# A change to a kernel

A Trainium2 kernel in raw Bass. Each change is traced through the code before it is run; then its result is given, and at the end why.

## The inputs

From the reference program:

~~~python
kernel_name = 'mk_sandwich_d2_jaxref_r8_f634f7'
~~~

The reference program's inputs, by name, type and shape:

~~~text
L0_attn_x: float32 [2, 512, 256]
L0_attn_rms_w: float32 [256]
L0_attn_wq: float32 [256, 256]
L0_attn_bq: float32 [256]
L0_attn_wk: float32 [256, 256]
L0_attn_bk: float32 [256]
L0_attn_wv: float32 [256, 256]
L0_attn_bv: float32 [256]
L0_attn_wo: float32 [256, 256]
L0_attn_bo: float32 [256]
L0_ffn_router_w: float32 [8, 256]
L0_ffn_down_w: float32 [8, 16, 256]
L0_ffn_up_w: float32 [8, 256, 16]
L1_attn_wq: float32 [256, 256]
L1_attn_wk: float32 [256, 256]
L1_attn_wv: float32 [256, 256]
L1_attn_wo: float32 [256, 256]
L1_attn_lq1: float32 [32]
L1_attn_lk1: float32 [32]
L1_attn_lq2: float32 [32]
L1_attn_lk2: float32 [32]
L1_ffn_router_w: float32 [256, 64]
L1_ffn_router_bias: float32 [64]
L1_ffn_wg: float32 [64, 256, 64]
L1_ffn_wu: float32 [64, 256, 64]
L1_ffn_wd: float32 [64, 64, 256]
L1_ffn_swg: float32 [2, 256, 256]
L1_ffn_swu: float32 [2, 256, 256]
L1_ffn_swd: float32 [2, 256, 256]
~~~

## The kernel

This version passes the check below. Parts that the changes do not touch are left out, as marked.

~~~python
import math
from contextlib import ExitStack
import numpy as np
import concourse.bass as bass
from concourse import mybir
P = 128
B, S, D = 2, 512, 256
TOK = B * S
NT = TOK // P
TB = S // P
KT = D // P
HEADS0, HD0 = 16, 16
ROT = HD0 // 2
MAPS = 16
HEADS1, HD1 = 8, 32
HH = HD1 // 2
E0, I0 = 8, 16
E1, F1, TOPK1 = 64, 64, 4
SH, HS = 2, 256
# ... lines 20 to 23 left out
SLOT = (32, 64)
DH = (ROT, HH)
GROUPS = (4, 8)
# ... lines 27 to 42 stand in the diff
        H = sb("H", [P, NT, D])
        XN = sb("XN", [P, NT, D])
        XT = sb("XT", [P, B, KT, S])
        XTall = XT[:, :, :, :]
        QK = sb("QK", [P, 2, 2 * D])
        RA = sb("RA", [P, 2 * D])
        RB = sb("RB", [P, 2 * D])
        QP0 = sb("QP0", [P, B, TB, 2 * D])
# ... lines 51 to 66 stand in the diff
        wo_sb = sb("wo_sb", [P, KT, D])
        bqkv_sb = sb("bqkv_sb", [P, 3 * D])
        bo_sb = sb("bo_sb", [P, D])
        rms_sb = sb("rms_sb", [P, KT])
        wrd_sb = sb("wrd_sb", [P, KT, E0 + E0 * I0])
        up_sb = sb("up_sb", [P, D])
# ... lines 73 to 75 left out
        rb_sb = sb("rb_sb", [P, E1])
        iota_f = sb("iota_f", [P, E1])
# ... lines 78 to 85 left out
        rs1 = sb("rs1", [P, 2, 32])
        den = sb("den", [P, HEADS0])
# ... lines 88 to 107 stand in the diff
        s_ld = sem("s_ld")
        s_x = sem("s_x")
# ... lines 110 to 112 left out
        s_dv = sem("s_dv")
        s_ac = sem("s_ac")
        s_pool = sem("s_pool")
# ... lines 116 to 120 left out
        s_xn = sem("s_xn")
# ... lines 122 to 137 left out
        s_pv = sem("s_pv")
# ... lines 139 to 142 left out
        s_ont = sem("s_ont")
        s_wo = sem("s_wo")
# ... lines 145 to 152 stand in the diff
        s_aw = sem("s_aw")
        s_awps = sem("s_awps")
# ... lines 155 to 157 left out
        s_lamd = sem("s_lamd")
        s_lame = sem("s_lame")
# ... lines 160 to 176 stand in the diff
        def slot(l, m):
            per = P // SLOT[l]
# ... lines 179 to 187 left out
        def split_parts(dv, did, settle, qp, kp, rq, rk, d):
# ... lines 189 to 193 left out
            did(dv.tensor_tensor(qp[:, :, 2 * d:3 * d], rq, qp[:, :, 0:d], ALU.subtract))
            did(dv.tensor_tensor(kp[:, :, d:2 * d], rk, kp[:, :, 0:d], ALU.subtract), s_pad)
        @block.sync
# ... lines 197 to 203 stand in the diff
            sp.dma_start(bqkv_sb[:, :], bqkv0.partition_broadcast(P)).then_inc(s_w0, 16)
            sp.dma_start(rope_sb[:, :, :, :], rope).then_inc(s_w0, 16)
            sp.dma_start(bo_sb[:, :], bo0.partition_broadcast(P)).then_inc(s_w0, 16)
            sp.dma_start(wo_sb[:, :, :], wo0.rearrange("(k p) n -> p k n", p=P)).then_inc(s_w0, 16)
            sp.dma_start(wrd_sb[:, :, :], wrd0.rearrange("(k p) n -> p k n", p=P)).then_inc(s_w0, 16)
            sp.dma_start(up_sb[:, :], up0).then_inc(s_w0, 16)
            sp.dma_start(lv_sb[:, :, :].rearrange("p a c -> p (a c)"), lvec.partition_broadcast(P)).then_inc(s_ld, 16)
            sp.dma_start(r1_sb[:, :, :], router1.rearrange("(k p) n -> p k n", p=P)).then_inc(s_ld, 16)
            sp.dma_start(rb_sb[:, :], rbias1.partition_broadcast(P)).then_inc(s_ld, 16)
            sp.wait_ge(s_qkv, NT)
# ... lines 214 to 240 stand in the diff
            sp.dma_start(out[S:TOK, :].rearrange("(t p) d -> p t d", p=P), X[:, TB:NT, :]).then_inc(s_out, 16)
            sp.wait_ge(s_out, 32)
        @block.gpsimd
# ... lines 244 to 249 stand in the diff
                pe.wait_ge(s_xn, 2 * k + b + 1)
                for kt in range(KT):
                    for i in range(TB):
                        mm = pe.transpose(bank(2 * b + kt)[:, i * P:(i + 1) * P],
                                          XN[:, b * TB + i, kt * P:(kt + 1) * P], ident[:, :])
                mm.then_inc(s_xtps, 1)
            def project(l, b, i):
# ... lines 257 to 262 left out
                for kt in range(KT):
                    mm = pe.matmul(bank(6 + i % 2)[:, 0:D], XT[:, b, kt, i * P:(i + 1) * P],
                                   wq_sb[:, kt, 2 * D:3 * D], start=(kt == 0), stop=(kt == KT - 1))
                mm.then_inc(s_qkv, 1)
            def turn_padded(l, b, i):
                c = b * TB + i
                pe.wait_ge(s_pad, l * NT + c + 1)
                for n, (q, g0) in enumerate(tunits(l)):
# ... lines 271 to 280 left out
                    mm.then_inc(s_tps, 1)
# ... lines 282 to 323 left out
            def weigh1(b, q):
# ... lines 325 to 328 left out
                G = q // 2
                for j in range(TB):
# ... lines 331 to 334 left out
                    for k in range(4):
                        pr = PR[:, (base + k) % PSLOTS, PCOL[j]:PCOL[j] + S - j * P]
                        mm = pe.matmul(bank(7)[32 * k:32 * k + 32, j * P:S], ones32[:, :], pr,
                                       start=(j == 0), stop=(j == TB - 1), tile_position=(0, 32 * k))
                mm.then_inc(s_pv, 1)
# ... lines 340 to 345 left out
            def scores_n(l, b, n):
# ... lines 347 to 350 left out
                g, row = slot(l, m)
                o = bank(3 * (n % 2), 3)
                for j in (0, 1, 3, 2):
# ... lines 354 to 357 left out
                    mm = pe.matmul(blk[:, 0:P], identb[:, :], masksb[:, 0, :], start=False, stop=True)
                mm.then_inc(s_sc, 1)
            def out_proj(l, b, i, lhs):
                c = b * TB + i
                if c >= 2:
                    pe.wait_ge((s_woe, s_woe1)[l], c - 1)
                for kt in range(KT):
# ... lines 365 to 371 stand in the diff
                turn_tokens(0, b)
            for b in range(B):
                prepare(0, b)
            for b in range(B):
                pe.wait_ge(s_tev, tcount(0, B - 1, TB - 1))
                pe.wait_ge(s_qkve, NT)
# ... lines 378 to 389 left out
                for i in range(TB):
# ... lines 391 to 393 left out
                    for g in range(4):
                        mm = pe.transpose(bank(i % 2)[:, g * P:(g + 1) * P], OT[:, g, i * P:(i + 1) * P], ident[:, :])
                    mm.then_inc(s_otps, 1)
# ... lines 397 to 402 left out
                    mm.then_inc(s_ontps, 1)
# ... lines 404 to 408 left out
            for b in range(B):
# ... lines 410 to 418 left out
                mm.then_inc(s_rd, 1)
            for b in range(B):
# ... lines 421 to 423 left out
                mm.then_inc(s_awps, 1)
                pe.wait_ge(s_awt, b + 1)
                for i in range(TB):
                    mm = pe.matmul(bank(4 + 2 * b + i // 2)[:, i % 2 * D:(i % 2 + 1) * D], RA[:, i * P:(i + 1) * P],
                                   up_sb[:, :], start=True, stop=True)
                mm.then_inc(s_up, 1)
# ... lines 430 to 436 left out
            pe.wait_ge(s_qkve1, NT)
# ... lines 438 to 445 left out
            pe.wait_ge(s_woe1, NT)
            for b in range(B):
                turn_tokens(3, b)
            for b in range(B):
                pe.wait_ge(s_xt, 6 + b + 1)
                for i in range(TB):
                    for kt in range(KT):
# ... lines 453 to 503 stand in the diff
            counts = {}
            def did(ins, s=None):
                s = s or s_ac
                ins.then_inc(s, 1)
                counts[id(s)] = counts.get(id(s), 0) + 1
                last[:] = [s, counts[id(s)]]
            def settle():
                sc.wait_ge(last[0], last[1])
# ... lines 512 to 519 left out
            def store_xt(k, b):
                sc.wait_ge(s_xtps, 2 * k + b + 1)
                for kt in range(KT):
                    ins = sc.activation(XT[:, b, kt, :], bank(2 * b + kt), ACT.Copy,
# ... lines 524 to 531 left out
            def exps(l, b):
                for n in range(MAPS):
                    c = (2 * l + b) * MAPS + n
                    sc.wait_ge(s_sc, c + 1)
                    if c >= PSLOTS:
                        sc.wait_ge(s_pv, (c - PSLOTS) // 4 + 1)
# ... lines 538 to 582 left out
            for b in range(B):
                for i in range(TB):
                    c = b * TB + i
                    sc.wait_ge(s_qkv, NT + c + 1)
                    if c >= 2:
                        sc.wait_ge(s_pad, NT + c - 1)
# ... lines 589 to 595 left out
            for b in range(B):
                for i in range(TB):
                    c = b * TB + i
                    sc.wait_ge(s_wo, NT + c + 1)
# ... lines 600 to 604 left out
            for b in range(B):
                store_xt(3, b)
# ... lines 607 to 631 stand in the diff
        def _(dv):
            last = [None, 0]
            counts = {}
            def did(ins, s=None):
                s = s or s_dv
                ins.then_inc(s, 1)
                counts[id(s)] = counts.get(id(s), 0) + 1
                last[:] = [s, counts[id(s)]]
            def settle():
                dv.wait_ge(last[0], last[1])
# ... lines 642 to 654 left out
            def add_norm(k, b):
                normalise(k, b, H, H)
                settle()
                t = slice(b * TB, (b + 1) * TB)
                did(dv.tensor_tensor(X[:, t, :], X[:, t, :], H[:, t, :], ALU.add))
# ... lines 660 to 669 stand in the diff
            did(dv.memset(KP0[:, :, :], 0.0))
            did(dv.memset(VA[:, :, :, :], 0.0))
# ... lines 672 to 766 left out
            def choose(b, E, k, lg, bias):
                src = lgs[:, :, 0:E]
                did(dv.tensor_reduce(red[:, 0:TB], lg, AX.X, ALU.max))
                if bias is not None:
                    did(dv.tensor_tensor(src, lg, bias, ALU.add))
                else:
                    did(dv.tensor_copy(src, lg))
                settle()
                did(dv.tensor_tensor(shl[:, :, 0:E], lg, red[:, 0:TB].unsqueeze(2).broadcast_to([P, TB, E]), ALU.subtract))
                for i in range(TB):
                    did(dv.max(top[:, i, :], lgs[:, i, 0:E]))
                settle()
                for i in range(TB):
                    did(dv.max_index(idx[:, i, :], top[:, i, :], lgs[:, i, 0:E]))
                settle()
                did(dv.tensor_copy(idxf[:, :, :], idx[:, :, :]))
                for n in range(k):
                    settle()
                    did(dv.tensor_tensor((oh if n == 0 else oh2)[:, :, 0:E], bc(iota_f[:, 0:E], TB),
                                         idxf[:, :, n].unsqueeze(2).broadcast_to([P, TB, E]), ALU.is_equal))
                    if n:
                        settle()
                        did(dv.tensor_tensor(oh[:, :, 0:E], oh[:, :, 0:E], oh2[:, :, 0:E], ALU.add))
# ... lines 790 to 827 left out
            for b in range(B):
                for i in range(TB):
# ... lines 830 to 839 left out
                    if c >= 2:
                        dv.wait_ge(s_tps, 2 * NT + 4 * (c - 1))
# ... lines 842 to 844 left out
            for b in range(B):
                for q in range(4):
                    dv.wait_ge(s_pv, 8 + b * 4 + q + 1)
                    G, half = q // 2, q % 2
# ... lines 849 to 861 left out
            for b in range(B):
                add_norm(5, b)
                stats(6, b, X)
# ... lines 865 to 907 stand in the diff
            for b in range(B):
                normalise(7, b, H, H)
                settle()
# ... lines 911 to 917 stand in the diff
    ang = (np.arange(S, dtype=np.float32)[:, None] * freqs[None, :]).astype(np.float64)
    cos, sin = np.cos(ang), np.sin(ang)
    even = (np.arange(ROT) % 2 == 0)[None, :]
    rope = np.stack([np.where(even, cos, sin), np.where(even, -sin, cos), cos, sin], axis=1).astype(np.float32)
    rope = np.ascontiguousarray(rope.reshape(TB, P, 4, ROT).transpose(1, 0, 2, 3))
# ... lines 923 to 939 stand in the diff
        "wqkv0": c(np.concatenate([a["L0_attn_wq"], a["L0_attn_wk"], a["L0_attn_wv"]], axis=1)),
        "bqkv0": c(np.concatenate([a["L0_attn_bq"], a["L0_attn_bk"], a["L0_attn_bv"]])),
        "wo0": c(a["L0_attn_wo"]), "bo0": c(a["L0_attn_bo"]),
        "wrd0": c(np.concatenate([a["L0_ffn_router_w"].T, a["L0_ffn_down_w"].reshape(E0 * I0, D).T], axis=1)),
        "up0": c(a["L0_ffn_up_w"].transpose(0, 2, 1).reshape(E0 * I0, D)),
        "wqkv1": c(np.concatenate([a["L1_attn_wq"].T, a["L1_attn_wk"].T, a["L1_attn_wv"].T], axis=1)),
# ... lines 946 to 952 stand in the diff
    from concourse.bass_utils import run_bass_kernel_spmd
    arrays = {**layouts({k: np.asarray(v) for k, v in inputs.items()}), **constants()}
# ... lines 955 to 961 stand in the diff
~~~

## The check

Each version is built for the chip and then run in the instruction-level simulator with its race detector on. The run must end, and the outputs must be finite and agree with the reference within bounds. A version can fail by a data race, a semaphore race, a deadlock, NaN or inf, wrong values, a read of memory that it has not written, or a refusal by the build. The simulator fills memory that was never written with NaN and refuses most reads of bytes that still belong to an earlier tile.

## Change 1, to the kernel above

~~~diff
--- before.py
+++ after.py
@@ -27,16 +27,23 @@
 PCOL = [0, 512, 1024, 896]
 PW = 1280
 PSLOTS = 6
-PAIRS = E1 // 2 + SH * HS // P
-RING = 4
-def build(nc, x, rms_w, wqkv0, bqkv0, wo0, bo0, wrd0, up0, wqkv1, wo1, lvec, router1, rbias1, wmoe,
-          rope, ident_in, mask_in, out, comb_dram):
-    f32, f32r, bf16, u32 = mybir.dt.float32, mybir.dt.float32r, mybir.dt.bfloat16, mybir.dt.uint32
+NSB = SH * HS // P
+NTILE = -(-(TOK * TOPK1 + E1 * (P - 1)) // P // 8) * 8
+U = 8
+LAG_GU, LAG_TA, LAG_D = 1, 3, 5
+NBODY = NTILE // U
+MAGIC = 12582912.0
+def build(nc, x, rms_w, wqkv0, bqkv0, wo0, bo0, wrd0, up0, wqkv1, wo1, lvec, router1, rbias1, wgu1, wd1,
+          wsgu, wsd, rope, ident_in, mask_in, before_in, out, h_dram, y_dram):
+    f32, f32r, bf16, f16 = mybir.dt.float32, mybir.dt.float32r, mybir.dt.bfloat16, mybir.dt.float16
+    u32, i32 = mybir.dt.uint32, mybir.dt.int32
     ALU, ACT, AX = mybir.AluOpType, mybir.ActivationFunctionType, mybir.AxisListType
     ctx = ExitStack()
     with ctx:
         def sb(name, shape, dt=f32):
             return ctx.enter_context(nc.sbuf_tensor(name, shape, dt))
+        def at(name, offset, shape, dt):
+            return nc.alloc_sbuf_tensor_at(name, shape, dt, offset=offset)
         def sem(name):
             return ctx.enter_context(nc.semaphore(name))
         X = sb("X", [P, NT, D])
@@ -51,16 +58,19 @@
         KP0 = sb("KP0", [P, 2, 2 * D])
         QKP1 = QP0[:, :, :, :].rearrange("p b t c -> p b (t c)").rearrange(
             "p r (a c) -> p r a c", a=2)
-        QT = sb("QT", [P, B, 8, S], f32r)
-        KTr = sb("KTr", [P, B, 8, S], f32r)
+        arena = sb("arena", [P, 3 * 8192])
+        base = nc.lookup_mloc(arena).addr
+        QT = at("QT", base, [P, B, 8, S], f32r)
+        KTr = at("KTr", base + 4 * 8192, [P, B, 8, S], f32r)
+        PR = at("PR", base + 8 * 8192, [P, PSLOTS, PW], f32)
+        WGU = arena[:, 0:E1 * KT * P]
+        WD = arena[:, E1 * KT * P:E1 * KT * P + E1 // 2 * D]
         VA = sb("VA", [P, NT, HEADS0, 32])
         V1 = VA[:, :, :, :].rearrange("p t h c -> p t (h c)")[:, :, 0:D]
-        PR = sb("PR", [P, PSLOTS, PW])
         OT = sb("OT", [P, 4, S])
         ones32 = sb("ones32", [P, 32])
         ident = sb("ident", [P, P])
         identb = sb("identb", [P, P], bf16)
-        masks = sb("masks", [P, 2, P])
         masksb = sb("masksb", [P, 2, P], bf16)
         rope_sb = sb("rope_sb", [P, TB, 4, ROT])
         wq_sb = sb("wq_sb", [P, KT, 3 * D])
@@ -88,20 +98,56 @@
         lgs = sb("lgs", [P, TB, E1])
         shl = sb("shl", [P, TB, E1])
         exl = sb("exl", [P, TB, E1])
-        oh = sb("oh", [P, TB, E1])
-        oh2 = sb("oh2", [P, TB, E1])
+        oh = sb("oh", [P, TB, E0])
+        oh2 = sb("oh2", [P, TB, E0])
         top = sb("top", [P, TB, 8])
         idx = sb("idx", [P, TB, 8], u32)
         idxf = sb("idxf", [P, TB, 8])
         red = sb("red", [P, 2 * TB])
         eps_sb = sb("eps_sb", [P, 2])
         NA, NB = RA, RB
-        ringW = PR[:, 0:3, :].rearrange("p a c -> p (a c)")[:, 0:RING * 768].rearrange(
-            "p (r c) -> p r c", r=RING)
-        combB = QP0[:, :, :, :].rearrange("p b t c -> p (b t c)").rearrange("p (r c) -> p r c", r=4)
-        act = OT[:, 0:2, :]
-        act2 = OT[:, 2:4, :]
-        combT = QK[:, :, :].rearrange("p a c -> p (a c)")
+        q0 = QP0[:, :, :, :].rearrange("p b t c -> p (b t c)")
+        XG = q0[:, 0:U * D].rearrange("p (r c) -> p r c", r=U)
+        XGT = q0[:, U * D:U * D + 4 * D].rearrange("p (r c) -> p r c", r=4)
+        Y = q0[:, U * D + 4 * D:U * D + 8 * D].rearrange("p (r c) -> p r c", r=4)
+        kf = KP0[:, :, :].rearrange("p r c -> p (r c)")
+        A = kf[:, 0:4 * P].rearrange("p (r c) -> p r c", r=4)
+        AT = kf[:, 4 * P:8 * P].rearrange("p (r c) -> p r c", r=4)
+        SG = up_sb[:, :].rearrange("p (r c) -> p r c", r=4)
+        vf = VA[:, :, :, :].rearrange("p t h c -> p (t h c)")
+        OH = vf[:, 0:NT * TOPK1 * E1].rearrange("p (t k e) -> p t k e", t=NT, k=TOPK1)
+        PRD = vf[:, NT * TOPK1 * E1:2 * NT * TOPK1 * E1].rearrange("p (t k e) -> p t k e", t=NT, k=TOPK1)
+        NC = NT * TOPK1
+        LO1 = vf[:, NC * E1:2 * NC * E1].bitcast(f16).rearrange("p (n c) -> p n c", n=NC)
+        HI1 = wq_sb[:, :, :].rearrange("p k c -> p (k c)").bitcast(f16).rearrange(
+            "p (n c) -> p n c", n=NC)
+        WSGU = H[:, :, :].rearrange("p t c -> p (t c)").rearrange("p (n c) -> p n c", n=NSB)
+        WSD = QK[:, :, :].rearrange("p a c -> p (a c)").rearrange("p (n c) -> p n c", n=NSB)
+        SACT = [OT[:, 2 * (n % 2):2 * (n % 2) + 2, :].rearrange("p a c -> p (a c)") if n < 2 else
+                XN[:, 4 * (n % 2):4 * (n % 2) + 4, :].rearrange("p a c -> p (a c)") for n in range(NSB)]
+        MKF = RA[:, :].rearrange("p (t e) -> p t e", e=E1)
+        MK = sb("MK", [P, NT, E1], bf16)
+        before = sb("before", [P, P], bf16)
+        onesb = sb("onesb", [P, P], bf16)
+        ones64 = sb("ones64", [P, E1])
+        iota16 = sb("iota16", [P, P], f16)
+        iotaf = RA[:, P:2 * P]
+        tokid = sb("tokid", [P, NT])
+        tile_no = sb("tile_no", [P, 1])
+        tcnt = bqkv_sb[:, 0:4 * E1].rearrange("p (a e) -> p a e", a=4)
+        slotf = sb("slotf", [P, NC])
+        hi = sb("hi", [P, NC])
+        lo = sb("lo", [P, NC])
+        wk = sb("wk", [P, NC])
+        wsum = sb("wsum", [P, 2 * NT])
+        slotu = sb("slotu", [P, NC], u32)
+        tok_of = sb("tok_of", [P, NTILE], u32)
+        ecol = sb("ecol", [P, 2])
+        ediag = sb("ediag", [P, P], bf16)
+        erow = bqkv_sb[:, 4 * E1:4 * E1 + 2 * NTILE].rearrange("p (a t) -> p a t", a=2)
+        odd = sb("odd", [P, 2, NTILE])
+        TABG = sb("TABG", [1, NTILE + 2 * U], i32)
+        TABW = sb("TABW", [1, NTILE + 2 * U], i32)
         PSUM = ctx.enter_context(nc.psum_tensor("PSUM", [P, 8, 512], f32))
         def bank(n, k=1):
             return PSUM[:, n:n + k, :].rearrange("p a c -> p (a c)")
@@ -145,8 +191,6 @@
         s_woe = sem("s_woe")
         s_qkve1 = sem("s_qkve1")
         s_woe1 = sem("s_woe1")
-        s_ones = sem("s_ones")
-        s_g1 = sem("s_g1")
         s_rd = sem("s_rd")
         s_lmax = sem("s_lmax")
         s_ex = sem("s_ex")
@@ -160,17 +204,34 @@
         s_rt = sem("s_rt")
         s_rte = sem("s_rte")
         s_rex = sem("s_rex")
-        s_comb = sem("s_comb")
-        s_cps = sem("s_cps")
-        s_cT = sem("s_cT")
-        s_cd = sem("s_cd")
-        s_wr = [sem(f"s_wr{r}") for r in range(RING)]
+        s_oh = sem("s_oh")
+        s_rank = sem("s_rank")
+        s_ediag = sem("s_ediag")
+        s_eps = sem("s_eps")
+        s_hot = sem("s_hot")
+        s_tok = sem("s_tok")
+        s_idx = sem("s_idx")
+        s_hd = sem("s_hd")
+        s_wgu = sem("s_wgu")
+        s_wd = sem("s_wd")
+        s_ws = sem("s_ws")
         s_gu = sem("s_gu")
         s_sg = sem("s_sg")
         s_gt = sem("s_gt")
-        s_dn = sem("s_dn")
-        s_yT = sem("s_yT")
-        s_yps = sem("s_yps")
+        s_gx = [sem(f"s_gx{r}") for r in range(U)]
+        s_tx = sem("s_tx")
+        s_xe = sem("s_xe")
+        s_gup = sem("s_gup")
+        s_sgs = sem("s_sgs")
+        s_a = sem("s_a")
+        s_ta = sem("s_ta")
+        s_ate = sem("s_ate")
+        s_d = sem("s_d")
+        s_ye = sem("s_ye")
+        s_st = [sem(f"s_st{r}") for r in range(4)]
+        s_yg = [sem(f"s_yg{r}") for r in range(U)]
+        s_sd = sem("s_sd")
+        s_mx = sem("s_mx")
         s_fin = sem("s_fin")
         s_out = sem("s_out")
         block = ctx.enter_context(nc.Block())
@@ -197,7 +258,8 @@
         def _(sp):
             sp.dma_start(X[:, 0:TB, :], x[0:S, :].rearrange("(t p) d -> p t d", p=P)).then_inc(s_x, 16)
             sp.dma_start(ident[:, :], ident_in).then_inc(s_ld, 16)
-            sp.dma_start(masks[:, :, :], mask_in).then_inc(s_ld, 16)
+            sp.dma_start(RB[:, 0:2 * P].rearrange("p (a c) -> p a c", a=2), mask_in).then_inc(s_ld, 16)
+            sp.dma_start(RA[:, 0:P], before_in).then_inc(s_ld, 16)
             sp.dma_start(X[:, TB:NT, :], x[S:TOK, :].rearrange("(t p) d -> p t d", p=P)).then_inc(s_x, 16)
             sp.dma_start(rms_sb[:, :], rms_w).then_inc(s_w0, 16)
             sp.dma_start(wq_sb[:, :, :], wqkv0.rearrange("(k p) n -> p k n", p=P)).then_inc(s_w0, 16)
@@ -214,27 +276,27 @@
             sp.dma_start(wq_sb[:, :, :], wqkv1.rearrange("(k p) n -> p k n", p=P)).then_inc(s_w1, 16)
             sp.wait_ge(s_wo, NT)
             sp.dma_start(wo_sb[:, :, :], wo1.rearrange("(k p) n -> p k n", p=P)).then_inc(s_w1o, 16)
-            sp.wait_ge(s_cT, 2)
-            sp.wait_ge(s_ones, 1)
-            sp.dma_start(comb_dram[0:E1, :], combT[0:E1, :]).then_inc(s_cd, 16)
-            sp.dma_start(comb_dram[E1:2 * PAIRS, :], H[0:2 * PAIRS - E1, 0:4, :].rearrange("p t c -> p (t c)")).then_inc(s_cd, 16)
-            sp.wait_ge(s_cd, 32)
-            wblk = wmoe.rearrange("(a r) p c -> a r p c", r=RING)
-            cblk = comb_dram.rearrange("(a r h) t -> a r h t", r=RING, h=2)
-            def load(it, r, first):
-                if not first:
-                    sp.wait_ge(s_dn, 2 * RING * it + 2 * (r - RING + 1))
-                at = it if first else bass.ds(it, 1)
-                w = wblk[at, r] if first else wblk[at, r].rearrange("a p c -> p (a c)")
-                sp.dma_start(ringW[:, r, :], w).then_inc(s_wr[r], 16)
-                for h in range(2):
-                    row = cblk[at, r, h] if first else cblk[at, r, h].rearrange("a t -> (a t)")
-                    sp.dma_start(combB[64 * h:64 * h + 64, r, :], row.partition_broadcast(64)).then_inc(s_wr[r], 16)
-            for r in range(RING):
-                load(0, r, True)
-            with sp.Fori(1, PAIRS // RING) as it:
-                for r in range(RING):
-                    load(it, r, False)
+            sp.wait_ge(s_pv, 16)
+            for n in range(4):
+                e = slice(16 * n, 16 * (n + 1))
+                sp.dma_start(WGU[:, n * 4096:(n + 1) * 4096].rearrange("p (e c) -> p e c", e=16),
+                             wgu1[e, :, :].rearrange("e p c -> p e c")).then_inc(s_wgu, 16)
+            sp.wait_ge(s_xn, 7)
+            sp.dma_start(h_dram[0:S, :].rearrange("(t p) d -> p t d", p=P), XN[:, 0:TB, :]).then_inc(s_hd, 16)
+            sp.wait_ge(s_xn, 8)
+            sp.dma_start(WSGU, wsgu.rearrange("n p c -> p n c")).then_inc(s_ws, 16)
+            sp.dma_start(WSD, wsd.rearrange("n p c -> p n c")).then_inc(s_ws, 16)
+            sp.dma_start(h_dram[S:TOK, :].rearrange("(t p) d -> p t d", p=P), XN[:, TB:NT, :]).then_inc(s_hd, 16)
+            for n in range(2):
+                sp.dma_start(WD[:, n * 4096:(n + 1) * 4096].rearrange("p (e c) -> p e c", e=16),
+                             wd1[16 * n:16 * (n + 1), :, :].rearrange("e p c -> p e c")).then_inc(s_wd, 16)
+            def store(i, m, row):
+                sp.wait_ge(s_ye, i + 1)
+                sp.dma_start(row, Y[:, m % 4, :]).then_inc(s_st[m % 4], 16)
+            y_rows = y_dram.rearrange("(j m p) d -> j m p d", m=U, p=P)
+            with sp.Fori(0, NBODY) as j:
+                for m in range(U):
+                    store(U * j + m, m, y_rows[bass.ds(j, 1), m].rearrange("a p d -> (a p) d"))
             sp.wait_ge(s_fin, 1)
             sp.dma_start(out[0:S, :].rearrange("(t p) d -> p t d", p=P), X[:, 0:TB, :]).then_inc(s_out, 16)
             sp.wait_ge(s_fin, 2)
@@ -244,6 +306,29 @@
         def _(pool):
             pool.iota(iota_f[:, :], [[1, E1]], base=0, channel_multiplier=0,
                       allow_small_or_imprecise_dtypes=True).then_inc(s_pool, 1)
+            pool.iota(iotaf[:, :], [[1, P]], base=0, channel_multiplier=0,
+                      allow_small_or_imprecise_dtypes=True).then_inc(s_pool, 1)
+            pool.iota(tokid[:, :], [[P, NT]], base=0, channel_multiplier=1,
+                      allow_small_or_imprecise_dtypes=True).then_inc(s_pool, 1)
+            pool.iota(tile_no[:, :], [[1, 1]], base=0, channel_multiplier=1,
+                      allow_small_or_imprecise_dtypes=True).then_inc(s_pool, 1)
+            pool.wait_ge(s_hd, 32)
+            pool.wait_ge(s_idx, 1)
+            for i in range(NTILE):
+                if i >= U:
+                    pool.wait_ge(s_tx, i - U + 1)
+                pool.indirect_dma_start(out=XG[:, i % U, :], out_offset=None, in_=h_dram,
+                                        in_offset=bass.IndirectOffsetOnAxis(ap=tok_of[:, i:i + 1], axis=0)
+                                        ).then_inc(s_gx[i % U], 16)
+            pool.wait_ge(s_tx, NTILE)
+            for r in range(4):
+                pool.wait_ge(s_st[r], 16 * NTILE // 4)
+            for n in range(NC):
+                if n >= U:
+                    pool.wait_ge(s_mx, n - U + 1)
+                pool.indirect_dma_start(out=XG[:, n % U, :], out_offset=None, in_=y_dram,
+                                        in_offset=bass.IndirectOffsetOnAxis(ap=slotu[:, n:n + 1], axis=0)
+                                        ).then_inc(s_yg[n % U], 16)
         @block.tensor
         def _(pe):
             def turn_tokens(k, b):
@@ -365,7 +450,7 @@
                     mm = pe.matmul(bank(4 + i % 2)[:, 0:D], lhs(kt), wo_sb[:, kt, :],
                                    start=(kt == 0), stop=(kt == KT - 1))
                 mm.then_inc(s_wo, 1)
-            pe.wait_ge(s_ld, 80)
+            pe.wait_ge(s_ld, 96)
             pe.wait_ge(s_w0, 128)
             pe.wait_ge(s_const, 1)
             for b in range(B):
@@ -453,51 +538,100 @@
                         mm = pe.matmul(bank(4 + b)[:, i * E1:(i + 1) * E1], XT[:, b, kt, i * P:(i + 1) * P],
                                        r1_sb[:, kt, :], start=(kt == 0), stop=(kt == KT - 1))
                 mm.then_inc(s_rt, 1)
-            for b in range(B):
-                pe.wait_ge(s_comb, b + 1)
-                for i in range(TB):
-                    mm = pe.transpose(bank(6 + b)[0:E1, i * P:(i + 1) * P], exl[:, i, :], ident[:, :])
-                mm.then_inc(s_cps, 1)
-            pe.wait_ge(s_cT, 2)
-            pe.wait_ge(s_rte, B)
-            def gate_up(n, r, h):
-                for part in range(2):
+            def shared_up(n):
+                if n == 0:
+                    pe.wait_ge(s_ws, 32)
+                for h in range(2):
+                    if n:
+                        pe.wait_ge(s_gt, 2 * n + h - 1)
+                    for part in range(2):
+                        for kt in range(KT):
+                            w0 = (part * KT + kt) * P
+                            mm = pe.matmul(bank(2 * h + part), WSGU[:, n, w0:w0 + P], XT[:, h, kt, :],
+                                           start=(kt == 0), stop=(kt == KT - 1))
+                    mm.then_inc(s_gu, 1)
+            shared_up(0)
+            pe.wait_ge(s_oh, B)
+            for c in range(NT):
+                o = bank(6)[:, c * E1:(c + 1) * E1]
+                pe.matmul(o, before[:, :], MK[:, c, :], start=True, stop=(c == 0))
+                for c2 in range(c):
+                    pe.matmul(o, onesb[:, :], MK[:, c2, :], start=False, stop=(c2 == c - 1))
+            for c in range(NT):
+                mm = pe.matmul(bank(7)[:, 0:E1], onesb[:, :], MK[:, c, :], start=(c == 0), stop=(c == NT - 1))
+            mm.then_inc(s_rank, 1)
+            shared_up(1)
+            pe.wait_ge(s_ediag, 1)
+            pe.matmul(bank(7)[:, 0:P], onesb[:, :], ediag[:, :], start=True, stop=True).then_inc(s_eps, 1)
+            shared_up(2)
+            for n in range(NC):
+                if n % (NC // 2) == 0:
+                    pe.wait_ge(s_hot, n // (NC // 2) + 1)
+                mm = pe.matmul(bank(5)[:, 0:NTILE], LO1[:, n, :], HI1[:, n, 0:NTILE], start=(n == 0), stop=(n == NC - 1))
+            mm.then_inc(s_tok, 1)
+            shared_up(3)
+            def loads(j):
+                vals = []
+                for tab, top in ((TABG, (E1 - 1) * KT * P), (TABW, (E1 // 2 - 1) * D)):
+                    for q in range(U // 4):
+                        _, v = nc.values_load_multi_w_load_instructions(
+                            tab[0:1, bass.ds(U * j + 4 * q, 4)], engines=[mybir.EngineType.PE], min_val=0, max_val=top,
+                            skip_runtime_bounds_check_because="the expert is at most 63")
+                        vals += v
+                return vals[0:U], vals[U:2 * U]
+            def step(i, m, gu, wd):
+                fixed = isinstance(i, int)
+                def has(lag):
+                    return not fixed or 0 <= i - lag < NTILE
+                def wait(s, value):
+                    if not fixed or value > 0:
+                        pe.wait_ge(s, value)
+                if has(0):
+                    pe.wait_ge(s_gx[m], 2 * i - 2 * m + 16)
+                    wait(s_xe, i - 1)
                     for kt in range(KT):
-                        w0 = (part * KT + kt) * P
-                        mm = pe.matmul(bank(2 * h + part), ringW[:, r, w0:w0 + P], XT[:, h, kt, :],
-                                       start=(kt == 0), stop=(kt == KT - 1))
-                mm.then_inc(s_gu, 1)
-            def down(r, h, start, stop):
-                for half in range(2):
-                    mm = pe.matmul(bank(4 + 2 * h + half), ringW[:, r, 512 + half * P:512 + (half + 1) * P],
-                                   act[:, h, :], start=start, stop=stop, skip_group_check=True)
-                mm.then_inc(s_dn, 1)
-            def blocks(it, r, first):
-                n = RING * it
-                for h in range(2):
-                    if not (first and r == 0):
-                        pe.wait_ge(s_gt, 2 * (n + r) + h - 1)
-                    if h == 0:
-                        pe.wait_ge(s_wr[r], 48 * it + 48)
-                    gate_up(n, r, h)
-                if not (first and r == 0):
-                    for h in range(2):
-                        pe.wait_ge(s_gt, 2 * (n + r) + h - 1)
-                        down((r - 1) % RING, h, first and r == 1, False)
-            for r in range(RING):
-                blocks(0, r, True)
-            with pe.Fori(1, PAIRS // RING) as it:
-                for r in range(RING):
-                    blocks(it, r, False)
-            for h in range(2):
-                pe.wait_ge(s_gt, 2 * PAIRS - 1 + h)
-                down(RING - 1, h, False, True)
-            pe.wait_ge(s_yT, 4)
+                        mm = pe.transpose(bank(m % 2)[:, kt * P:(kt + 1) * P], XG[:, m, kt * P:(kt + 1) * P], ident[:, :])
+                    mm.then_inc(s_tx, 1)
+                if has(LAG_D):
+                    t, r = i - LAG_D, (m - LAG_D) % 4
+                    pe.wait_ge(s_ate, t + 1)
+                    wait(s_ye, t - 1)
+                    pe.matmul(bank(6 + r % 2)[:, 0:D], AT[:, r, :], WD[:, bass.ds(wd[m], D)],
+                              start=True, stop=True).then_inc(s_d, 1)
+                if has(LAG_GU):
+                    t, r = i - LAG_GU, (m - LAG_GU) % 4
+                    pe.wait_ge(s_xe, t + 1)
+                    wait(s_a, t - 1)
+                    for kt in range(KT):
+                        mm = pe.matmul(bank(2 + r % 2)[:, 0:P], XGT[:, r, kt * P:(kt + 1) * P],
+                                       WGU[:, bass.ds(gu[m] + kt * P, P)], start=(kt == 0), stop=(kt == KT - 1))
+                    mm.then_inc(s_gup, 1)
+                if has(LAG_TA):
+                    t, r = i - LAG_TA, (m - LAG_TA) % 4
+                    pe.wait_ge(s_a, t + 1)
+                    wait(s_ate, t - 1)
+                    pe.transpose(bank(4 + r % 2)[:, 0:P], A[:, r, :], ident[:, :]).then_inc(s_ta, 1)
+            pe.wait_ge(s_wgu, 64)
+            pe.wait_ge(s_wd, 32)
+            pe.wait_ge(s_idx, 1)
+            pe.wait_ge(s_gt, 2 * NSB)
+            gu, wd = loads(0)
+            for m in range(U):
+                step(m, m, gu, wd)
+            with pe.Fori(1, NBODY) as j:
+                gu, wd = loads(j)
+                for m in range(U):
+                    step(U * j + m, m, gu, wd)
+            gu, wd = loads(NBODY)
+            for m in range(LAG_D):
+                step(NTILE + m, m, gu, wd)
+            pe.wait_ge(s_ye, NTILE)
             for c in range(NT):
-                for half in range(2):
-                    mm = pe.transpose(bank(c // 2)[:, (c % 2) * D + half * P:(c % 2) * D + (half + 1) * P],
-                                      OT[:, 2 * (c // TB) + half, c % TB * P:(c % TB + 1) * P], ident[:, :])
-                mm.then_inc(s_yps, 1)
+                for n in range(NSB):
+                    mm = pe.matmul(bank(c // 2)[:, c % 2 * D:(c % 2 + 1) * D], SACT[n][:, c * P:(c + 1) * P], WSD[:, n, :],
+                                   start=(n == 0), stop=(n == NSB - 1))
+                if c % 2:
+                    mm.then_inc(s_sd, 1)
         @block.scalar
         def _(sc):
             last = [None, 0]
@@ -607,25 +741,32 @@
             for g in range(B):
                 sc.wait_ge(s_rte, g + 1)
                 did(sc.activation(exl[:, :, :], shl[:, :, :], ACT.Exp), s_rex)
-                sc.wait_ge(s_cps, g + 1)
-                did(sc.activation(combT[0:E1, g * S:(g + 1) * S], bank(6 + g)[0:E1, :], ACT.Copy), s_cT)
-            def silus(it, r):
-                n = RING * it
+            for n in range(NSB):
                 for h in range(2):
-                    sc.wait_ge(s_gu, 2 * (n + r) + h + 1)
-                    if isinstance(n, int) and n + r == 0:
-                        pass
-                    else:
-                        sc.wait_ge(s_gt, 2 * (n + r) + h - 1)
-                    sc.activation(act2[:, h, :], bank(2 * h), ACT.Silu).then_inc(s_sg, 1)
-            for r in range(RING):
-                silus(0, r)
-            with sc.Fori(1, PAIRS // RING) as it:
-                for r in range(RING):
-                    silus(it, r)
-            sc.wait_ge(s_dn, 2 * PAIRS)
-            for k in range(4):
-                did(sc.activation(OT[:, k, :], bank(4 + k), ACT.Copy), s_yT)
+                    sc.wait_ge(s_gu, 2 * n + h + 1)
+                    if n:
+                        sc.wait_ge(s_gt, 2 * n + h - 1)
+                    did(sc.activation((RA, RB)[h][:, :], bank(2 * h), ACT.Silu), s_sg)
+            def step(i, m):
+                fixed = isinstance(i, int)
+                def wait(s, value):
+                    if not fixed or value > 0:
+                        sc.wait_ge(s, value)
+                if not fixed or i < NTILE:
+                    sc.wait_ge(s_tx, i + 1)
+                    wait(s_gup, i - 3)
+                    sc.activation(XGT[:, m % 4, :], bank(m % 2)[:, 0:D], ACT.Copy).then_inc(s_xe, 1)
+                if not fixed or i >= 1:
+                    r = (m - 1) % 4
+                    sc.wait_ge(s_gup, i)
+                    wait(s_a, i - 4)
+                    sc.activation(SG[:, r, :], bank(2 + r % 2)[:, 0:F1], ACT.Silu).then_inc(s_sgs, 1)
+            for m in range(U):
+                step(m, m)
+            with sc.Fori(1, NBODY) as j:
+                for m in range(U):
+                    step(U * j + m, m)
+            step(NTILE, 0)
             for b in range(B):
                 rstd_of(7, b)
         @block.vector
@@ -660,10 +801,17 @@
                 settle()
             def bc(ap, n):
                 return ap.unsqueeze(1).broadcast_to([P, n, ap.shape[-1]])
-            dv.wait_ge(s_ld, 80)
+            dv.wait_ge(s_ld, 96)
             did(dv.tensor_copy(identb[:, :], ident[:, :]))
-            did(dv.tensor_copy(masksb[:, :, :], masks[:, :, :]))
+            did(dv.tensor_copy(masksb[:, :, :], RB[:, 0:2 * P].rearrange("p (a c) -> p a c", a=2)))
+            did(dv.tensor_copy(before[:, :], RA[:, 0:P]))
             did(dv.memset(ones32[:, :], 1.0))
+            did(dv.memset(onesb[:, :], 1.0))
+            did(dv.memset(ones64[:, :], 1.0))
+            did(dv.memset(TABG[:, :], 0))
+            did(dv.memset(TABW[:, :], 0))
+            dv.wait_ge(s_pool, 4)
+            did(dv.tensor_copy(iota16[:, :], iotaf[:, :]))
             did(dv.memset(eps_sb[:, 0:1], EPS))
             did(dv.memset(eps_sb[:, 1:2], HH * RMS_EPS1))
             did(dv.memset(QP0[:, :, :, :], 0.0))
@@ -865,43 +1013,135 @@
             for b in range(B):
                 normalise(6, b, X, XN, s_xn)
             for b in range(B):
+                t = slice(b * TB, (b + 1) * TB)
                 dv.wait_ge(s_rt, b + 1)
+                lg = bank(4 + b)[:, 0:TB * E1].rearrange("p (i e) -> p i e", e=E1)
                 if b:
-                    dv.wait_ge(s_cps, b)
-                lg = bank(4 + b)[:, 0:TB * E1].rearrange("p (i e) -> p i e", e=E1)
-                settle()
-                choose(b, E1, TOPK1, lg, bc(rb_sb[:, :], TB))
-                did(dv.memset(red[:, TB:2 * TB], 0.0), s_rte)
+                    dv.wait_ge(s_rex, b)
+                settle()
+                choose(b, E1, 0, lg, bc(rb_sb[:, :], TB))
+                settle()
+                did(dv.tensor_tensor(OH[:, t, :, :], iota_f[:, :].unsqueeze(1).unsqueeze(1).broadcast_to([P, TB, TOPK1, E1]),
+                                     idxf[:, :, 0:TOPK1].unsqueeze(3).broadcast_to([P, TB, TOPK1, E1]), ALU.is_equal), s_rte)
+                settle()
+                with nc.allow_low_precision(reason="zeros and ones"):
+                    did(dv.tensor_reduce(MK[:, t, :], OH[:, t, :, :].rearrange("p t k e -> p t e k"), AX.X, ALU.add), s_oh)
                 dv.wait_ge(s_rex, b + 1)
                 settle()
-                did(dv.tensor_tensor(oh[:, :, :], oh[:, :, :], exl[:, :, :], ALU.mult))
-                settle()
-                did(dv.tensor_reduce(red[:, 0:TB], oh[:, :, :], AX.X, ALU.add))
-                settle()
-                did(dv.reciprocal(red[:, TB:2 * TB], red[:, 0:TB]))
-                settle()
-                did(dv.tensor_tensor(exl[:, :, :], oh[:, :, :],
-                                     red[:, TB:2 * TB].unsqueeze(2).broadcast_to([P, TB, E1]), ALU.mult), s_comb)
-            did(dv.memset(H[:, 0:4, :], 1.0), s_ones)
-            def gated(it, r):
-                n = RING * it
+                did(dv.tensor_tensor(PRD[:, t, :, :], OH[:, t, :, :],
+                                     exl[:, :, :].unsqueeze(2).broadcast_to([P, TB, TOPK1, E1]), ALU.mult))
+                settle()
+                did(dv.tensor_reduce(wk[:, b * TB * TOPK1:(b + 1) * TB * TOPK1].rearrange("p (t k) -> p t k", k=TOPK1),
+                                     PRD[:, t, :, :], AX.X, ALU.add))
+            dv.wait_ge(s_rank, 1)
+            did(dv.tensor_scalar(tcnt[:, 0, :], bank(7)[:, 0:E1], (P - 1) / 2, 1.0 / P, ALU.add, ALU.mult))
+            settle()
+            did(dv.tensor_scalar(tcnt[:, 0, :], tcnt[:, 0, :], MAGIC, None, ALU.add))
+            settle()
+            did(dv.tensor_scalar(tcnt[:, 0, :], tcnt[:, 0, :], -MAGIC, None, ALU.add))
+            settle()
+            did(dv.tensor_tensor_scan(tcnt[:, 1, :], ones64[:, :], tcnt[:, 0, :], 0.0, ALU.mult, ALU.add))
+            settle()
+            did(dv.tensor_tensor(tcnt[:, 2, :], tcnt[:, 1, :], tcnt[:, 0, :], ALU.subtract))
+            did(dv.tensor_scalar(tcnt[:, 3, :], tcnt[:, 1, :], tile_no[:, 0:1], None, ALU.is_le))
+            settle()
+            did(dv.tensor_reduce(ecol[:, 0:1], tcnt[:, 3, :], AX.X, ALU.add))
+            did(dv.tensor_scalar(tcnt[:, 2, :], tcnt[:, 2, :], float(P), None, ALU.mult))
+            settle()
+            did(dv.tensor_scalar(ecol[:, 1:2], ecol[:, 0:1], float(E1 - 1), None, ALU.min))
+            settle()
+            did(dv.tensor_scalar(ediag[:, :], ident[:, :], ecol[:, 1:2], None, ALU.mult), s_ediag)
+            rank = bank(6).rearrange("p (t e) -> p t e", e=E1)
+            did(dv.tensor_tensor(MKF, rank, bc(tcnt[:, 2, :], NT), ALU.add))
+            settle()
+            did(dv.tensor_tensor(PRD, OH, MKF.unsqueeze(2).broadcast_to([P, NT, TOPK1, E1]), ALU.mult))
+            settle()
+            did(dv.tensor_reduce(slotf[:, :].rearrange("p (t k) -> p t k", k=TOPK1), PRD, AX.X, ALU.add))
+            settle()
+            did(dv.tensor_scalar(hi[:, :], slotf[:, :], -(P - 1) / 2, 1.0 / P, ALU.add, ALU.mult))
+            settle()
+            did(dv.tensor_scalar(hi[:, :], hi[:, :], MAGIC, None, ALU.add))
+            settle()
+            did(dv.tensor_scalar(hi[:, :], hi[:, :], -MAGIC, None, ALU.add))
+            settle()
+            did(dv.scalar_tensor_tensor(out=lo[:, :], in0=hi[:, :], scalar=-float(P), in1=slotf[:, :],
+                                        op0=ALU.mult, op1=ALU.add))
+            did(dv.tensor_copy(slotu[:, :], slotf[:, :]))
+            settle()
+            for n in range(NC):
+                did(dv.tensor_scalar(LO1[:, n, :], iota16[:, :], lo[:, n:n + 1], None, ALU.is_equal))
+                did(dv.tensor_scalar(HI1[:, n, 0:NTILE], iota16[:, 0:NTILE], hi[:, n:n + 1],
+                                     tokid[:, n // TOPK1:n // TOPK1 + 1], ALU.is_equal, ALU.mult),
+                    s_hot if n % (NC // 2) == NC // 2 - 1 else None)
+            dv.wait_ge(s_eps, 1)
+            did(dv.tensor_copy(erow[:, 0, :], bank(7)[:, 0:NTILE]))
+            settle()
+            did(dv.tensor_scalar(erow[:, 1, :], erow[:, 0, :], -0.5, 0.5, ALU.add, ALU.mult))
+            settle()
+            did(dv.tensor_scalar(erow[:, 1, :], erow[:, 1, :], MAGIC, None, ALU.add))
+            settle()
+            did(dv.tensor_scalar(erow[:, 1, :], erow[:, 1, :], -MAGIC, None, ALU.add))
+            settle()
+            did(dv.scalar_tensor_tensor(out=odd[:, 1, :], in0=erow[:, 1, :], scalar=-2.0, in1=erow[:, 0, :],
+                                        op0=ALU.mult, op1=ALU.add))
+            did(dv.tensor_scalar(TABG[:, LAG_GU:LAG_GU + NTILE], erow[0:1, 0, :], float(KT * P), None, ALU.mult))
+            did(dv.tensor_scalar(TABW[:, LAG_D:LAG_D + NTILE], erow[0:1, 1, :], float(D), None, ALU.mult))
+            settle()
+            did(dv.tensor_scalar(odd[:, 0, :], odd[:, 1, :], -1.0, 1.0, ALU.mult, ALU.add))
+            dv.wait_ge(s_tok, 1)
+            did(dv.tensor_copy(tok_of[:, :], bank(5)[:, 0:NTILE]), s_idx)
+            did(dv.tensor_reduce(wsum[:, 0:NT], wk[:, :].rearrange("p (t k) -> p t k", k=TOPK1), AX.X, ALU.add))
+            settle()
+            did(dv.reciprocal(wsum[:, NT:2 * NT], wsum[:, 0:NT]))
+            settle()
+            w3 = wk[:, :].rearrange("p (t k) -> p t k", k=TOPK1)
+            did(dv.tensor_tensor(w3, w3, wsum[:, NT:2 * NT].unsqueeze(2).broadcast_to([P, NT, TOPK1]), ALU.mult))
+            for n in range(NSB):
                 for h in range(2):
-                    if h == 0:
-                        dv.wait_ge(s_wr[r], 48 * it + 48)
-                    dv.wait_ge(s_sg, 2 * (n + r) + h + 1)
-                    dv.tensor_tensor(act2[:, h, :], act2[:, h, :], combB[:, r, h * S:(h + 1) * S], ALU.mult).then_inc(s_g1, 1)
-                    dv.wait_ge(s_g1, 2 * (n + r) + h + 1)
-                    if not (isinstance(n, int) and n + r == 0):
-                        dv.wait_ge(s_dn, 2 * (n + r) + h - 1)
-                    dv.tensor_tensor(act[:, h, :], act2[:, h, :], bank(2 * h + 1), ALU.mult).then_inc(s_gt, 1)
-            for r in range(RING):
-                gated(0, r)
-            with dv.Fori(1, PAIRS // RING) as it:
-                for r in range(RING):
-                    gated(it, r)
-            for c in range(0, NT, 2):
-                dv.wait_ge(s_yps, c + 2)
-                did(dv.tensor_copy(H[:, c:c + 2, :].rearrange("p t c -> p (t c)"), bank(c // 2)))
+                    dv.wait_ge(s_sg, 2 * n + h + 1)
+                    did(dv.tensor_tensor(SACT[n][:, h * S:(h + 1) * S], (RA, RB)[h][:, :], bank(2 * h + 1), ALU.mult), s_gt)
+            def step(i, m):
+                fixed = isinstance(i, int)
+                def has(lag):
+                    return not fixed or 0 <= i - lag < NTILE
+                def wait(s, value):
+                    if not fixed or value > 0:
+                        dv.wait_ge(s, value)
+                if has(LAG_D):
+                    t, r = i - LAG_D, (m - LAG_D) % 4
+                    dv.wait_ge(s_d, t + 1)
+                    wait(s_st[r], 4 * (i - m) + 16 * ((m - LAG_D) // 4))
+                    dv.tensor_copy(Y[:, r, :], bank(6 + r % 2)[:, 0:D]).then_inc(s_ye, 1)
+                if has(LAG_TA):
+                    t, r = i - LAG_TA, (m - LAG_TA) % 4
+                    dv.wait_ge(s_ta, t + 1)
+                    wait(s_d, t - 3)
+                    dv.tensor_copy(AT[:, r, :], bank(4 + r % 2)[:, 0:P]).then_inc(s_ate, 1)
+                if has(LAG_GU):
+                    t, r = i - LAG_GU, (m - LAG_GU) % 4
+                    dv.wait_ge(s_sgs, t + 1)
+                    wait(s_ta, t - 3)
+                    for half in range(2):
+                        par = odd[:, half, t:t + 1] if fixed else odd[:, half, bass.ds(t, 1)]
+                        ins = dv.scalar_tensor_tensor(out=A[:, r, half * F1:(half + 1) * F1], in0=SG[:, r, :], scalar=par,
+                                                      in1=bank(2 + r % 2)[:, F1:2 * F1], op0=ALU.mult, op1=ALU.mult)
+                    ins.then_inc(s_a, 1)
+            for m in range(U):
+                step(m, m)
+            with dv.Fori(1, NBODY) as j:
+                for m in range(U):
+                    step(U * j + m, m)
+            for m in range(LAG_D):
+                step(NTILE + m, m)
+            for n in range(NC):
+                c = n // TOPK1
+                dv.wait_ge(s_yg[n % U], 16 * (n // U + 1))
+                if n % TOPK1 == 0:
+                    dv.wait_ge(s_sd, c // 2 + 1)
+                settle()
+                did(dv.scalar_tensor_tensor(out=H[:, c, :], in0=XG[:, n % U, :], scalar=wk[:, n:n + 1],
+                                            in1=bank(c // 2)[:, c % 2 * D:(c % 2 + 1) * D] if n % TOPK1 == 0 else H[:, c, :],
+                                            op0=ALU.mult, op1=ALU.add), s_mx)
             settle()
             for b in range(B):
                 stats(7, b, H)
@@ -911,7 +1151,7 @@
                 t = slice(b * TB, (b + 1) * TB)
                 did(dv.tensor_tensor(X[:, t, :], X[:, t, :], H[:, t, :], ALU.add), s_fin)
 _ORDER = ["x", "rms_w", "wqkv0", "bqkv0", "wo0", "bo0", "wrd0", "up0", "wqkv1", "wo1", "lvec", "router1", "rbias1",
-          "wmoe", "rope", "ident_in", "mask_in"]
+          "wgu1", "wd1", "wsgu", "wsd", "rope", "ident_in", "mask_in", "before_in"]
 def constants():
     j = np.arange(ROT, dtype=np.float32)
     freqs = (10000.0 ** (j.astype(np.float64) * (-2.0 / HD0))).astype(np.float32)
@@ -923,17 +1163,15 @@
     a = np.arange(P)
     keyq = np.where(a[None, :] >= a[:, None], 0.0, NEG).astype(np.float32)
     return {"rope": rope, "ident_in": np.eye(P, dtype=np.float32),
+            "before_in": (a[:, None] < a[None, :]).astype(np.float32),
             "mask_in": np.ascontiguousarray(np.stack([keyq, keyq.T], axis=1))}
 def layouts(a):
     c = np.ascontiguousarray
     wg, wu, wd = a["L1_ffn_wg"], a["L1_ffn_wu"], a["L1_ffn_wd"]
-    def inner(w):
-        return w.reshape(E1 // 2, 2, KT, P, F1).transpose(0, 3, 2, 1, 4).reshape(E1 // 2, P, KT * P)
+    def experts(w):
+        return w.reshape(E1, KT, P, F1).transpose(0, 2, 1, 3)
     def shared(w):
-        return w.reshape(SH, KT, P, HS // P, P).transpose(0, 3, 2, 1, 4).reshape(SH * HS // P, P, KT * P)
-    gate = np.concatenate([inner(wg), shared(a["L1_ffn_swg"])])
-    up = np.concatenate([inner(wu), shared(a["L1_ffn_swu"])])
-    down = np.concatenate([wd.reshape(E1 // 2, P, D), a["L1_ffn_swd"].reshape(SH * HS // P, P, D)])
+        return w.reshape(SH, KT, P, HS // P, P).transpose(0, 3, 2, 1, 4).reshape(NSB, P, KT * P)
     return {
         "x": c(a["L0_attn_x"].reshape(TOK, D)),
         "rms_w": c(a["L0_attn_rms_w"].reshape(KT, P).T),
@@ -946,7 +1184,10 @@
         "wo1": c(a["L1_attn_wo"].T),
         "lvec": c(np.concatenate([a["L1_attn_lq1"], a["L1_attn_lk1"], a["L1_attn_lq2"], a["L1_attn_lk2"]])),
         "router1": c(a["L1_ffn_router_w"]), "rbias1": c(a["L1_ffn_router_bias"]),
-        "wmoe": c(np.concatenate([gate, up, down], axis=2)),
+        "wgu1": c(np.concatenate([experts(wg), experts(wu)], axis=3).reshape(E1, P, KT * P)),
+        "wd1": c(wd.reshape(E1 // 2, P, D)),
+        "wsgu": c(np.concatenate([shared(a["L1_ffn_swg"]), shared(a["L1_ffn_swu"])], axis=2)),
+        "wsd": c(a["L1_ffn_swd"].reshape(NSB, P, D)),
     }
 def kernel(**inputs):
     import concourse.bacc as bacc
@@ -955,7 +1196,8 @@
     nc = bacc.Bacc("TRN2", target_bir_lowering=False, num_devices=1)
     aps = [nc.dram_tensor(f"in_{n}", arrays[n].shape, mybir.dt.float32, kind="ExternalInput").ap() for n in _ORDER]
     out = nc.dram_tensor("out_x", (TOK, D), mybir.dt.float32, kind="ExternalOutput").ap()
-    comb_dram = nc.dram_tensor("comb_rows", (2 * PAIRS, TOK), mybir.dt.float32).ap()
-    build(nc, *aps, out, comb_dram)
+    h_dram = nc.dram_tensor("tokens", (TOK, D), mybir.dt.float32).ap()
+    y_dram = nc.dram_tensor("expert_outputs", (NTILE * P, D), mybir.dt.float32).ap()
+    build(nc, *aps, out, h_dram, y_dram)
     r = run_bass_kernel_spmd(nc, [{f"in_{n}": arrays[n] for n in _ORDER}], core_ids=[0])
     return r.results[0]["out_x"].reshape(B, S, D)
~~~

### Trace

1. The diff in order.
- Constants: NTILE = 96, U = 8, NBODY = 12, NC = 32. A 3*8192-word arena now holds QT, KTr and PR, then WGU and WD.
- Aliases: XG, XGT, Y on QP0; A, AT on KP0; SG on up_sb; OH, PRD, LO1 on VA; HI1 on wq_sb; WSGU on H; WSD on QK; SACT on OT and XN; MKF and iotaf on RA; tcnt and erow on bqkv_sb. `oh`, `oh2` shrink to E0.
- Semaphores: s_ones, s_g1, s_comb, s_cps, s_cT, s_cd, s_wr, s_dn, s_yT, s_yps go; s_oh through s_mx arrive.
- Sync: masks into RB, `before` into RA, then h_dram, WGU, WSGU, WSD and WD traffic, and y stores in a loop.
- Pool: four iotas, 96 gathers, 32 gathers.
- PE: `shared_up` on banks 0 to 3, rank on 6 and 7, token table on 5, expert pipeline, shared down.
- Scalar: silus into RA and RB, then a pipeline. Vector: tables, gating, pipeline, mix. Host: new layouts.

2. Sizes. -12224//128 = -96, //8 = -12, so NTILE = 96. WGU is 64*2*128 = 16384 words and WD is 32*256 = 8192, exactly 24576. PR needs 30720 bytes from offset 65536, below 98304. LO1 is 2048 words = 4096 f16 = 32*128. HI1 is 1536 words = 3072 f16 = 32*96. WSGU is 4*512 and WSD 4*256; both fill their hosts. The whole SBUF total cannot be formed from the printed allocations; named growth is about 4 KiB.

3. Can WGU land on live QT or KTr? `sp.wait_ge(s_pv, 16)` is 8 per layer times two, and the skill's TensorE page has matmuls complete in program order, so the readers have finished. PR is covered by the same wait. Closed.

4. Router part. For b=1 `choose` rewrites shl after `dv.wait_ge(s_rex, 1)`. Scalar rewrites exl after s_rte 2, raised by Vector after the settled read of exl for b=0. MK is raised per b through s_oh, and PE waits for B. Bank 7 is read into tcnt before s_ediag lets PE rewrite it. LO1 overwrites PRD only after the settled slotf reduce. These close.

5. RA has several users. Is it free when MKF is written? Vector issues `did(dv.tensor_tensor(MKF, rank, bc(tcnt[:, 2, :], NT), ALU.add))`, with MKF = `RA[:, :]`, all 512 words. Scalar, right after the exps, runs
`sc.wait_ge(s_gu, 2 * n + h + 1)` and `did(sc.activation((RA, RB)[h][:, :], bank(2 * h), ACT.Silu), s_sg)`.
For n=0, h=0 it waits only for s_gu >= 1; the s_gt wait is under `if n:`. PE raises s_gu to 1 in `shared_up(0)`, placed before `pe.wait_ge(s_oh, B)` and before s_rank.

6. Is there an edge from MKF to that silu? Scalar's last waits are s_rte 2 and s_gu 1. Vector raises s_rte 2 at the OH write of b=1, well before MKF. PE reaches s_gu 1 after s_ws 32 and s_rt. None depends on MKF. Is there an edge from the silu to MKF? Between OH and MKF, Vector waits on s_rex 2, s_rank 1 and its own settles. s_rex 2 is raised by the exp before the silu. s_rank comes from PE, which in `shared_up(0)` waits on s_ws only. Vector's first s_sg wait is in the gating loop, after s_idx. Neither direction exists.

7. By hand: PE finishes shared_up(0), scalar writes silu(bank 0) to RA, s_sg = 1. Vector later gets s_rank 1, adds rank and offsets into RA, then reads MKF for PRD. In gating n=0, h=0 it reads RA for SACT[0], which would hold slot numbers if the silu went first. If the silu came between MKF and PRD, the slots would be garbage. This is a write/write and a write/read conflict on the same SBUF bytes. For n >= 1 the s_gt waits order RA against gating, so only the first trip is open.

8. XN next. Sync stores `XN[:, TB:NT, :]` to h_dram with s_hd. Vector writes SACT[2] and SACT[3], XN tiles 0:4 and 4:8, after s_sg 5 to 8. Who waits on s_hd? Only `pool.wait_ge(s_hd, 32)`. Gating hangs on s_sg, s_gu, s_gt and s_ws; the second h store is issued after the two s_ws loads, and the skill's DMA page says completion is not FIFO per issuing engine. So a second overwrite of bytes a DMA reads is unordered, though in time the store would probably be long finished.

9. Expert pipeline. Trip m=0, j=1: `s_gx[0]` wants 2*8 - 0 + 16 = 32, the second gather. s_st: m=0, j=1 gives t=3, r=3, 32 + 16*(-2) = 0; m=1 gives t=4, r=0, 32 - 16 = 16, one store, right. The last trip, i = 95, waits s_gx[7] at 192 = 12*16. XG reuse waits s_tx i-7, so gather 8 follows transpose 0. Scalar's XGT write of i waits s_gup i-3, covering tile i-4. Y reuse goes through s_st. The tail runs t = 91 to 95. TABG is offset by LAG_GU and TABW by LAG_D, and both are written before s_idx. No cycle appears.

10. The mix: the second gathers wait for 24 stores on each s_st, 16*96/4 = 384. H is rewritten by Vector after s_sd, by which time WSGU's readers have finished. `settle()` orders the chained adds. Operands look legal for their engines: GpSimd touches no PSUM, and only one PSUM input appears per Vector instruction.

11. Ranking. The RA conflict of steps 5 to 7 is unordered on every schedule and also falls earliest in the run; XN is a second of the same kind. Wrong values would follow from RA, but the race detector should speak at the overlapping RA accesses. The remaining doubt is a build refusal over space. The forecast is a data race.

Verdict before the run: it fails with a data race (chance of passing: 4 in 100).

### Result

The version failed with a data race.

~~~text
RaceCondition: Single-core race (core 0)
WRITE(RA) without proper synchronization with prior op WRITE(RA) which is Activation instruction #226, but this WRITE is only synchronized with Activation instructions through #225.
Prior Instruction I-3949 : ACT Activation wait:S[s_gu]>=1 out=[dt.float32@RA_set:[[512, 128], [1, 512]]] in=[dt.float32@PSUM_set:[[4096, 128], [1, 512]], 0, 1, 0] func=ActivationFunctionType.Silu  update:S[s_sg]++1
Current Instruction I-5041 : DVE TensorTensor out=[dt.float32@RA_set:[[512, 128], [1, 512]]] in=[dt.float32@PSUM_set+3072:[[4096, 128], [1, 512]], dt.float32@bqkv_sb_set+128:[[768, 128], [0, 8], [1, 64]]] op=AluOpType.add  update:S[s_dv]++1
~~~

## Trying a fix

Steps 5 to 7 found it: I-3949 is the silu into `RA`, I-5041 the `MKF` add, synchronized only through Activation #225. `MKF` needs other bytes. Step 8's `XN` needs `s_hd`. Also, `shared_up(1)` awaits `s_gt` 1 before PE raises `s_eps`, which Vector's gating awaits: deadlock.

~~~diff
--- before.py
+++ after.py
@@ -126,5 +126,5 @@
         SACT = [OT[:, 2 * (n % 2):2 * (n % 2) + 2, :].rearrange("p a c -> p (a c)") if n < 2 else
                 XN[:, 4 * (n % 2):4 * (n % 2) + 4, :].rearrange("p a c -> p (a c)") for n in range(NSB)]
-        MKF = RA[:, :].rearrange("p (t e) -> p t e", e=E1)
+        MKF = OT[:, 0, :].rearrange("p (t e) -> p t e", e=E1)
         MK = sb("MK", [P, NT, E1], bf16)
         before = sb("before", [P, P], bf16)
@@ -561,8 +561,6 @@
                 mm = pe.matmul(bank(7)[:, 0:E1], onesb[:, :], MK[:, c, :], start=(c == 0), stop=(c == NT - 1))
             mm.then_inc(s_rank, 1)
-            shared_up(1)
             pe.wait_ge(s_ediag, 1)
             pe.matmul(bank(7)[:, 0:P], onesb[:, :], ediag[:, :], start=True, stop=True).then_inc(s_eps, 1)
-            shared_up(2)
             for n in range(NC):
                 if n % (NC // 2) == 0:
@@ -570,4 +568,6 @@
                 mm = pe.matmul(bank(5)[:, 0:NTILE], LO1[:, n, :], HI1[:, n, 0:NTILE], start=(n == 0), stop=(n == NC - 1))
             mm.then_inc(s_tok, 1)
+            shared_up(1)
+            shared_up(2)
             shared_up(3)
             def loads(j):
@@ -1097,4 +1097,5 @@
             w3 = wk[:, :].rearrange("p (t k) -> p t k", k=TOPK1)
             did(dv.tensor_tensor(w3, w3, wsum[:, NT:2 * NT].unsqueeze(2).broadcast_to([P, NT, TOPK1]), ALU.mult))
+            dv.wait_ge(s_hd, 32)
             for n in range(NSB):
                 for h in range(2):
~~~

`OT[:, 0, :]` has exactly the 512 words needed; attention is finished with it, and only Vector's later gating rewrites it, after settles. PE now raises `s_eps` and `s_tok` before its first `s_gt` wait, so the cycle is gone. Both token stores are issued without waiting for gating, so the `s_hd` wait adds no cycle. No space is added. The expert pipeline and its register loads were not reached by the failing run. Chance of passing: 72 in 100.

The patched version passed the check.

The run confirms that the three edits together give a version without the race that ends with right values; it was not run on a chip. The patch cures the fault by separating the bytes. The deadlock and the `XN` fault were read from code, and no run showed either alone. Moving `shared_up(1)` and `shared_up(2)` behind `s_tok` gives up their interleaving with the ranking, which could not have ended: `shared_up(2)` too waited for gating ahead of `s_tok`, which gating awaits. The `s_hd` wait also holds back `SACT[0]` and `SACT[1]`, which do not touch `XN`. "Attention is finished with it" rests partly on left-out lines.

## Why change 1 failed

Two engines that write the same bytes need a semaphore edge: the Trainium skill's overview says that engines are ordered only by semaphores. Before the change the silus wrote `act2` in `OT`, and the printed router code wrote nothing there.

A chip would be exposed to the conflict too, and only a silu after the `PRD` read escapes it. By the printed code the failing version would then hang before the gating product (not run on a chip).

The trace in hindsight. The forecast was right. Steps 5 and 6 decided it, and step 7 drew the consequences for the bytes of `RA`.

The trace missed the deadlock around `shared_up(1)`. So step 7 is false where it lets VectorE reach gating n=0, h=0, step 8's list of what gating depends on lacks `s_eps` and `s_tok`, and step 11's wrong values could not come out of a run that never ends. Step 9's "No cycle appears" holds at most for the expert pipeline. The race was reported first.

Step 2 left the SBUF total open because allocations are left out; the result settles that doubt, since the program was built and ran as far as the race. Step 8's second fault was not reached by that run, and its remark that the store "would probably be long finished" is a guess. In the patched version `dv.wait_ge(s_hd, 32)` stands before the gating loop, so both stores have landed before the first write into `XN`.

To carry over. When a change gives a scratch buffer several aliases, list every read and write of it by an engine or a DMA, and look for a wait, direct or through a chain, between each pair of which at least one writes. Check the first trip separately when its wait sits under a condition such as `if n:`.
